# A change to a kernel

A Trainium2 kernel in raw Bass for eight cores. Each change is traced through the code before it is run; then its result is given, and at the end why.

## The inputs

From the reference program:

~~~python
kernel_name = 'mk_seq_preln_d1_jaxref_1024_ce47e1'
~~~

The reference program's inputs, by name, type and shape, before any split over the cores:

~~~text
L0_attn_x: float32 [16, 2048, 1024]
L0_attn_Wq: float32 [1024, 1024]
L0_attn_Wk: float32 [1024, 1024]
L0_attn_Wv: float32 [1024, 1024]
L0_attn_Wf1: float32 [1024, 128]
L0_attn_Wf2: float32 [128, 1024]
L0_attn_Wbeta: float32 [1024, 8]
L0_attn_Wog1: float32 [1024, 128]
L0_attn_Wog2: float32 [128, 1024]
L0_attn_norm_w: float32 [1024]
L0_attn_Wo: float32 [1024, 1024]
L0_ffn_w1: float32 [1024, 4096]
L0_ffn_b1: float32 [4096]
L0_ffn_w2: float32 [4096, 1024]
L0_ffn_b2: float32 [1024]
~~~

## The kernel

This version passes the check below. Parts that the changes do not touch are left out, as marked.

~~~python
import numpy as np
import ml_dtypes
from contextlib import ExitStack
import concourse.bass as bass
import concourse.mybir as mybir
from concourse.bass_utils import run_bass_kernel_spmd
F32 = mybir.dt.float32
BF16 = mybir.dt.bfloat16
AF = mybir.ActivationFunctionType
ALU = mybir.AluOpType
BF = ml_dtypes.bfloat16
AX = mybir.AxisListType.X
BATCH, NCORES, SEQ, D, H, HD = 16, 8, 2048, 1024, 8, 128
C, MACRO, FFN = 64, 256, 4096
# ... lines 15 to 20 left out
U = 32
# ... lines 22 to 26 left out
def build_program():
# ... lines 28 to 32 left out
    wbf = {nm: nc.dram_tensor(f"wbf_{nm}", [128, 8 * D], BF16, kind="Internal")
           for nm in ("Wq", "Wk", "Wv", "Wo")}
    for nm, shp in (("w1", [D, FFN]), ("w2", [FFN, D])):
        wbf[nm] = nc.dram_tensor(f"wbf_{nm}", shp, BF16, kind="Internal")
# ... lines 37 to 42 left out
    rowpick = np.zeros((128, 8), dtype=BF)
    for hh in range(8):
        rowpick[hh, hh] = 1.0
        rowpick[32 + hh, hh] = 1.0
    c_rowpick = nc.inline_tensor(rowpick, name="c_rowpick")
    keep = np.ones((128, 8, C + 1), dtype=BF)
    keep[:, :, 0] = 0.0
    c_keep = nc.inline_tensor(keep.reshape(128, 8 * (C + 1)), name="c_keep")
    tosteps = np.zeros((128, 256), dtype=np.float32)
    for i in range(128):
# ... lines 53 to 58 stand in the diff
            return cx.enter_context(nc.sbuf_tensor(name, shape, dt))
        def sem(name):
            return ctx.enter_context(nc.semaphore(name))
        PS = [ctx.enter_context(nc.psum_tensor(f"PB{i}", [128, 512], F32)) for i in range(8)]
        ident = sb(ctx, "ident", [128, 128], BF16)
        W1q = [sb(ctx, f"W1_bf{i}", [128, 8 * D], BF16) for i in range(4)]
        e_w1 = [sem(f"e_w1_{i}") for i in range(4)]
# ... lines 66 to 68 left out
        bank_full = [sem(f"bank_full{i}") for i in range(8)]
        bank_read = [sem(f"bank_read{i}") for i in range(8)]
        RING_D, RING_C = (0, 1, 2), (3, 4, 5, 6, 7)
        USE, fills, turns = {}, [0] * 8, {}
        def next_bank(ring, *key):
            turn = turns.get(ring, 0)
            turns[ring] = turn + 1
            b = ring[turn % len(ring)]
            fills[b] += 1
            USE[key] = (b, fills[b])
            return b, fills[b]
        def valid(m):
            return 0 <= m < NMA
        d_const, d_small, d_x = sem("d_const"), sem("d_small"), sem("d_x")
        d_wa, d_wb, d_nw = sem("d_wa"), sem("d_wb"), sem("d_nw")
        d_wq0, d_wk0, d_wv0 = sem("d_wq0"), sem("d_wk0"), sem("d_wv0")
        d_wqs, d_wks, d_wos = sem("d_wqs"), sem("d_wks"), sem("d_wos")
        d_stage = [sem("d_stage0"), sem("d_stage1")]
        d_wvs, d_ffn, d_vh = sem("d_wvs"), sem("d_ffn"), sem("d_vh")
        d_x2 = [sem("d_x2a"), sem("d_x2b")]
        a_ln, a_sq, a_lam, a_e, a_dc, a_rv = (sem(n) for n in (
            "a_ln", "a_sq", "a_lam", "a_e", "a_dc", "a_rv"))
        a_s0b, a_ysq, a_rms, a_sp, a_z = (sem(n) for n in ("a_s0b", "a_ysq", "a_rms", "a_sp", "a_z"))
        v_set, v_wo, v_ln, v_xn, v_cmp, v_lm, v_el = (sem(n) for n in (
# ... lines 93 to 98 stand in the diff
            WA = W1q[0]
            WB = sb(ca, "WB", [128, 8 * D], BF16)
# ... lines 101 to 107 left out
            rowpick = sb(ca, "rowpick", [128, 8], BF16)
            keep = sb(ca, "keep", [128, 8 * (C + 1)], BF16)
            onescol = sb(ca, "onescol", [128, 1], BF16)
# ... lines 111 to 116 stand in the diff
            lncol = sb(ca, "lncol", [128, 32])
            q = W1q[1][:, 2048:4096]
# ... lines 119 to 123 left out
            lam = sb(ca, "lam", [128, U * (C + 1)])
            NE = 2
            E = [sb(ca, f"E{i}", [128, 8 * (C + 1)]) for i in range(NE)]
            Bt = [W1q[3][:, 0:4096], sb(ca, "Bt1", [128, U * 128], BF16)]
            Kt = W1q[2][:, 4096:8192]
            qd = [W1q[3][:, 4096:6144], sb(ca, "qd1", [128, U * C], BF16)]
# ... lines 130 to 132 left out
            TT = sb(ca, "TT", [128, U * 128], BF16)
# ... lines 134 to 138 left out
            cTf = sb(ca, "cTf", [128, 1024])
            Tl = sb(ca, "Tl", [128, 1024])
            tmp = sb(ca, "tmp", [128, 256])
            R = sb(ca, "R", [128, 16 * 128], BF16)
            W = sb(ca, "W", [128, 16 * 128], BF16)
# ... lines 144 to 147 left out
            ssc = sb(ca, "ssc", [128, 16])
            tosteps = sb(ca, "tosteps", [128, 256])
# ... lines 150 to 156 stand in the diff
                return t.rearrange("p (u w) -> p u w", w=w)
            M3, TT3, Tn3 = un(Mb, 128), un(TT[:], 128), un(Tn[:], 96)
            TT4 = TT[:].rearrange("p (u b h c) -> p u b h c", b=2, h=2, c=32)
            cN3, cT3, cM3 = un(cNf[:], 32), un(cTf[:], 32), un(cmpN, 32)
            lam3 = un(lam[:], C + 1)
            S3 = un(S0f[:], 128)
            S3b = un(S0b[:], 128)
# ... lines 164 to 252 left out
            def pe_v(e, d, i):
                s, j = i // 2, i % 2
                if i == 0:
                    if d == 0:
                        e.wait_ge(d_wv0, 16)
                    else:
                        e.wait_ge(d_wa, 32 * d)
                b, n = next_bank(RING_D, "v", d, i)
                e.wait_ge(bank_read[b], n - 1)
                for kk in range(8):
                    t = e.matmul(PS[b][:], lnT[:, kk * MACRO + s * 128:kk * MACRO + (s + 1) * 128],
                                 WA[:, kk * D + j * 512:kk * D + (j + 1) * 512],
                                 start=(kk == 0), stop=(kk == 7))
                t.then_inc(bank_full[b], 1)
# ... lines 267 to 286 left out
            def pe_steps(e, d):
                b, n = next_bank(RING_D, "cs", d)
                e.wait_ge(bank_read[b], n - 1)
                e.wait_ge(v_c, 3 * (d + 1))
                for c in range(2):
# ... lines 292 to 305 stand in the diff
                    if hp == 0:
                        e.wait_ge(v_sp, 2 * m + 2)
                        e.wait_ge(a_sp, 2 * m + 1)
                elif nm == "Z2":
                    ub, un_ = USE["U1", m, hp]
                    e.wait_ge(bank_read[ub], un_)
                    if hp == 0:
                        e.wait_ge(a_sp, 2 * m + 2)
                else:
                    zb, zn = USE["Z2", m, hp]
                    e.wait_ge(bank_read[zb], zn)
                    e.wait_ge(v_t21, 4 * m + hp + 1)
                for i in range(8):
                    u = 8 * hp + i
                    o = slice(i * 64, (i + 1) * 64)
                    if nm == "Z1":
                        t = e.matmul(PS[b][:, o], Mb[:, u * 128:(u + 1) * 128], TT4[:, u, :, 1, :],
                                     start=True, stop=True)
                    elif nm == "Z2":
                        t = e.matmul(PS[b][:, o], Mb[64:128, u * 128:(u + 1) * 128],
                                     TT[64:128, u * 128 + 64:(u + 1) * 128], start=True, stop=True)
                    else:
                        t = e.matmul(PS[b][0:96, o], Tn[:, u * 96:(u + 1) * 96],
                                     R[:, u * 64:(u + 1) * 64], start=True, stop=True)
                t.then_inc(bank_full[b], 1)
# ... lines 331 to 344 left out
            def pe_W(e, m, c):
                if c == 0:
                    e.wait_ge(d_vh, 64 * (m + 1))
                for g in range(4):
                    b, n = next_bank(RING_C, "W", m, c, g)
                    e.wait_ge(bank_read[b], n - 1)
                    rb, rn = USE["R", m, c, g]
# ... lines 352 to 395 left out
            def pe_lt(e, m):
                e.wait_ge(v_xn, 2 * (m + 1))
                for g in range(2):
# ... lines 399 to 401 left out
                    for i in range(8):
                        kk, s = 4 * g + i // 2, i % 2
                        t = e.transpose(psb(b)[:, i * 128:(i + 1) * 128],
                                        xn[:, s * D + kk * 128:s * D + (kk + 1) * 128], IDB)
                    t.then_inc(bank_full[b], 1)
            def pe_rs(e, m):
                b, n = next_bank(RING_C, "rs", m)
                e.wait_ge(bank_read[b], n - 1)
                for h in range(8):
                    e.wait_ge(a_ysq, 4 * m + h // 2 + 1)
# ... lines 412 to 418 stand in the diff
                    e.wait_ge(bank_read[b], n - 1)
                    for h2 in range(2):
                        h = 2 * hp + h2
                        t = e.matmul(PS[b][:, h2 * 256:(h2 + 1) * 256],
# ... lines 423 to 428 stand in the diff
                    e.wait_ge(bank_read[yb], yn_)
                for i in range(4):
                    s, j = i // 2, i % 2
                    b, n = next_bank(RING_D, "wo", m, i)
                    e.wait_ge(bank_read[b], n - 1)
                    for h in range(8):
                        t = e.matmul(PS[b][:], y[:, h * MACRO + s * 128:h * MACRO + (s + 1) * 128],
                                     WB[:, h * D + j * 512:h * D + (j + 1) * 512],
# ... lines 437 to 451 stand in the diff
                        for hp in range(4):
                            pe_merge(e, m, "U1", hp)
                    if vd:
                        pe_qk(e, d, "q", 1)
                    if vm:
                        for hp in range(4):
                            pe_merge(e, m, "Z2", hp)
                    if vd:
# ... lines 460 to 483 left out
                    if vm:
                        pe_W(e, m, 1)
                        pe_SO(e, m, 1)
                    if vn:
                        pe_Kt(e, n)
                    if vd:
                        pe_ss(e, d)
                        pe_fo(e, d)
# ... lines 492 to 506 stand in the diff
                e.wait_ge(d_x, 16 * (m + 1))
                for s in range(2):
                    for half in range(2):
                        c0 = s * D + half * 512
                        e.bn_stats(lncol[:, 12 * s + 6 * half:12 * s + 6 * half + 6],
# ... lines 512 to 515 left out
            def dve_norm(e, m):
                e.wait_ge(a_ln, 2 * (m + 1))
                if m:
# ... lines 519 to 525 stand in the diff
                                    ALU.subtract, ALU.mult).then_inc(v_xn, 1)
            def dve_lt(e, m):
                for g in range(2):
                    b, n = USE["lt", m, g]
                    e.wait_ge(bank_full[b], n)
                    e.tensor_copy(lnT[:, g * 1024:(g + 1) * 1024], psb(b)).then_inc(bank_read[b], 1)
            def dve_M(e, n):
                sb_, sn = USE["cs", n]
                e.wait_ge(bank_read[sb_], sn)
                for i in range(8):
                    b, f = USE["M", n, i]
                    e.wait_ge(bank_full[b], f)
                    if n:
                        zb, zn = USE["Z2", n - 1, i // 2]
                        e.wait_ge(bank_full[zb], zn)
# ... lines 541 to 543 left out
                    e.tensor_tensor(M3[:, u:u + 4, :], un(PS[b][:], 128), cb, ALU.mult).then_inc(bank_read[b], 1)
            def dve_mul(e, n, hp):
                us = slice(hp * 1024, (hp + 1) * 1024)
                ks = k[:, hp * 512:(hp + 1) * 512].rearrange("p (u t) -> p u t", t=C)
                k2 = ks.unsqueeze(3).broadcast_to((128, 8, C, 2))
# ... lines 549 to 554 left out
                if n == 1 and hp == 0:
                    e.wait_ge(d_wos, 48)
# ... lines 557 to 562 left out
                e.tensor_tensor(Bt[n % 2][:, us].rearrange("p (u t s) -> p u t s", t=C, s=2), k2,
                                two_steps(Em, 0, C), ALU.mult).then_inc(v_mul, 1)
                e.tensor_tensor(un(qd[n % 2][:, hp * 512:(hp + 1) * 512], C),
                                un(q[:, hp * 512:(hp + 1) * 512], C),
                                un(Em[:], C + 1)[:, :, 1:C + 1], ALU.mult).then_inc(v_mul, 1)
            def dve_Aq(e, n, hp):
# ... lines 569 to 574 left out
                e.tensor_tensor(un(Aq[:, hp * 512:(hp + 1) * 512], C), un(PS[b][:], C), mb,
                                ALU.mult).then_inc(bank_read[b], 1)
            def dve_compact(e, n):
# ... lines 578 to 580 left out
                if n:
                    e.wait_ge(a_sp, 2 * n)
                for b in range(4):
                    r = slice(32 * b, 32 * b + 32)
                    e.tensor_copy(cM3[r, :, :], M3[r, :, 32 * b:32 * b + 32]).then_inc(v_cmp, 1)
                e.wait_ge(v_cmp, 4 * (n + 1))
# ... lines 587 to 629 stand in the diff
                e.wait_ge(a_lam, 8 * d + 2 * hp + 2)
                e.tensor_tensor_scan(lam[:, sl], keep[:], lam[:, sl], 0.0, ALU.mult,
                                     ALU.add).then_inc(v_scan, 1)
# ... lines 633 to 639 left out
            def dve_c(e, d):
                eb, en = USE["be", d]
                e.wait_ge(bank_read[eb], en)
                e.tensor_scalar(ceb[:, 0:16], ceb[:, 0:16], 1.0, None, ALU.add).then_inc(v_c, 1)
# ... lines 644 to 647 left out
                e.scalar_tensor_tensor(ceb[:, 16:32], ssc[:], EPS_K, ceb[:, 0:16],
                                       ALU.add, ALU.mult).then_inc(v_ss, 1)
# ... lines 650 to 652 left out
                e.tensor_scalar(ceb[:, 16:32], ceb[:, 16:32], -2.0, None, ALU.mult).then_inc(v_c, 1)
# ... lines 654 to 659 left out
            def dve_merge(e, m, half):
                for hp in (2 * half, 2 * half + 1):
# ... lines 662 to 666 left out
                    e.tensor_copy(TT3[64:96, us, 96:128], p3[64:96, :, 32:64]).then_inc(bank_read[b], 1)
                    e.wait_ge(bank_read[b], n)
                    e.transpose(Tn3[32:64, us, 0:32], TT3[0:32, us, 32:64]).then_inc(v_t21, 1)
            def dve_R(e, m, c):
                p = 32 * (m % 3)
                for g in range(4):
                    b, n = USE["R", m, c, g]
                    e.wait_ge(bank_full[b], n)
                    if c == 0:
                        zb, zn = USE["U2", m, g]
                    else:
                        zb, zn = USE["W", m, 0, g]
                    e.wait_ge(bank_full[zb], zn)
                    cb = cc[:, p + 8 * g + c:p + 8 * g + 8:2].unsqueeze(2).broadcast_to((128, 4, 128))
                    e.tensor_tensor(un(R[:, g * 512:(g + 1) * 512], 128), un(PS[b][:], 128), cb,
                                    ALU.mult).then_inc(bank_read[b], 1)
            def dve_SO(e, m, c):
                for g in range(4):
                    b, n = USE["S", m, c, g]
                    e.wait_ge(bank_full[b], n)
                    if m or c:
                        e.wait_ge(g_dec, 4 * (2 * m + c - 1) + g + 1)
                    ss = S0f[:, g * 512:(g + 1) * 512]
                    e.tensor_tensor(ss, PS[b][:], ss, ALU.add).then_inc(bank_read[b], 1)
                    if g % 2:
                        half = g // 2
# ... lines 693 to 698 stand in the diff
                                ob, on = USE["wo", m - 1, 3]
                                e.wait_ge(bank_full[ob], on)
                        ya = y[:].rearrange("p (a c t) -> p a c t", c=2, t=C)[:, 8 * half:8 * half + 8, c, :]
                        ga = gate[:].rearrange("p (a c t) -> p a c t", c=2, t=C)[:, 8 * half:8 * half + 8, c, :]
                        e.scalar_tensor_tensor(ya, ga, 1.0, un(PS[b][:], C), ALU.add,
                                               ALU.mult).then_inc(bank_read[b], 1)
            def dve_hl(e, m):
# ... lines 706 to 709 left out
                else:
                    e.wait_ge(g_set, 5)
# ... lines 712 to 714 left out
            def dve_bc(e, m, hp):
                b, n = USE["bc", m, hp]
                e.wait_ge(bank_full[b], n)
                e.wait_ge(a_ysq, 4 * (m + 1))
                yh = y[:, hp * 512:(hp + 1) * 512]
                e.tensor_tensor(yh, PS[b][:], yh, ALU.mult).then_inc(bank_read[b], 1)
            def dve_wo(e):
                e.wait_ge(d_nw, 16)
                for kp in range(4):
# ... lines 724 to 730 stand in the diff
                e.wait_ge(v_wo, 4)
                e.memset(S0f[:], 0.0)
                e.memset(S0b[:], 0.0).then_inc(v_set, 1)
            def dve_a(e):
# ... lines 735 to 742 left out
                for it in range(-2, NMA):
                    m, n, d = it, it + 1, it + 2
                    vm, vn, vd, vl = valid(m), valid(n), valid(d), valid(it + 3)
# ... lines 746 to 751 left out
                    if vn:
                        dve_mul(e, n, 1)
                    if vm:
                        dve_merge(e, m, 1)
                    if vn:
                        dve_mul(e, n, 2)
# ... lines 758 to 778 stand in the diff
                        dve_hl(e, m)
# ... lines 780 to 808 stand in the diff
                e.wait_ge(a_ln, 2 * m + 1)
                if m:
# ... lines 811 to 867 left out
            def act_f2(e, d, hp):
                b, n = USE["f2", d, hp]
                e.wait_ge(bank_full[b], n)
                if d == 0 and hp == 0:
                    e.wait_ge(g_set, 1)
                l3 = lam3[:, 8 * hp:8 * hp + 8, 1:C + 1]
                e.activation(l3, un(PS[b][:], C), AF.Exp, scale=-1.0).then_inc(bank_read[b], 1)
# ... lines 875 to 885 left out
            def act_e(e, d, idx):
                hp, j = idx // 2, 8 * d + idx
                e.wait_ge(v_scan, 4 * d + hp + 1)
                if j >= NE:
                    jm, jh = (j - NE) // 8, (j - NE) % 8 // 2
                    if idx % 2:
                        e.wait_ge(g_mul, 4 * jm + jh + 1)
                    else:
                        e.wait_ge(v_mul, 8 * jm + 2 * jh + 2)
                e.activation(E[j % NE][:], lam[:, hp * 520:(hp + 1) * 520], AF.Exp,
                             scale=1.0 if idx % 2 else -1.0).then_inc(a_e, 1)
# ... lines 897 to 903 left out
            def act_clear(e, m):
                b, n = USE["U2", m, 3]
                e.wait_ge(bank_full[b], n)
                b, n = USE["W", m, 1, 3]
                e.wait_ge(bank_full[b], n)
                z3 = zcol[:].unsqueeze(2)
                e.copy(Tn3[32:64, :, 0:32], z3[32:64].broadcast_to((32, U, 32))).then_inc(a_z, 1)
                e.copy(TT3[0:32, :, 32:64], z3[0:32].broadcast_to((32, U, 32))).then_inc(a_z, 1)
# ... lines 912 to 918 stand in the diff
                    else:
# ... lines 920 to 930 stand in the diff
                    t = e.copy(dst[r, :, 32 * b:32 * b + 32], src[r, :, :])
                t.then_inc(a_sp, 1)
            def act_merge(e, m, nm, hp):
                b, n = USE[nm, m, hp]
                e.wait_ge(bank_full[b], n)
                if nm == "U2":
# ... lines 937 to 947 stand in the diff
                    e.copy(R[:, hp * 512:(hp + 1) * 512], PS[b][:]).then_inc(bank_read[b], 1)
            def act_W(e, m, c, g):
                b, n = USE["W", m, c, g]
                e.wait_ge(bank_full[b], n)
                if m or c:
                    pm, pc = (m, 0) if c else (m - 1, 1)
                    for key in (("S", pm, pc, g), ("O", pm, pc, g // 2)):
                        rb, rn = USE[key]
                        e.wait_ge(bank_full[rb], rn)
# ... lines 957 to 959 left out
                e.copy(W[:, g * 512:(g + 1) * 512], PS[b][:]).then_inc(bank_read[b], 1)
# ... lines 961 to 990 left out
            def act_out(e, m, i):
                b, n = USE["wo", m, i]
                e.wait_ge(bank_full[b], n)
                if i < 2:
# ... lines 995 to 1000 stand in the diff
            def act_a(e):
                e.wait_ge(v_set, 1)
                act_ln(e, 0)
# ... lines 1004 to 1020 stand in the diff
                            act_merge(e, m, "Z2", hp)
                    if vn:
                        act_e(e, n, 6)
                        act_e(e, n, 7)
                        act_dc(e, n)
                    if vm:
# ... lines 1027 to 1036 left out
                    for c in range(2):
# ... lines 1038 to 1044 left out
                        if vd:
                            act_k(e, d, 2 + c)
                    for hp in range(4):
                        if vn:
                            act_Kt(e, n, hp)
                        if vm:
# ... lines 1051 to 1056 stand in the diff
                    if vm:
                        act_rms(e, m)
                    if vd:
                        act_be(e, d)
# ... lines 1061 to 1069 stand in the diff
                us = slice(hp * 1024, (hp + 1) * 1024)
                ks = k[:, hp * 512:(hp + 1) * 512].rearrange("p (u t) -> p u t", t=C)
                k2 = ks.unsqueeze(3).broadcast_to((128, 8, C, 2))
# ... lines 1073 to 1079 left out
                e.tensor_tensor(Kt[:, us].rearrange("p (u t s) -> p u t s", t=C, s=2), k2,
                                two_steps(E[j % NE], 0, C), ALU.mult).then_inc(g_mul, 1)
            def pool_state(e, m, c):
# ... lines 1083 to 1086 left out
                for g in (1, 3):
# ... lines 1088 to 1091 left out
                    e.tensor_tensor(S3b[:, 4 * g:4 * g + 4, :], S3[:, 4 * g:4 * g + 4, :], dc(g),
                                    ALU.mult).then_inc(g_s0b, 1)
                for g in range(4):
# ... lines 1095 to 1099 left out
                    e.tensor_tensor(s3, s3, dc(g), ALU.mult).then_inc(g_dec, 1)
            def pool_v(e, d):
# ... lines 1102 to 1105 left out
                for s in range(2):
# ... lines 1107 to 1109 left out
                    v3 = un(v[:, s * D:(s + 1) * D], 128)
                    e.tensor_tensor(v3, v3, rv[:, p + 8 * s:p + 8 * s + 8].unsqueeze(2).broadcast_to((128, 8, 128)),
# ... lines 1112 to 1118 stand in the diff
            def pool_a(e):
                for dst, nm in ((WA, "Wq"), (WB, "Wk")):
                    e.dma_start(dst[:].rearrange("p (k j) -> p k j", k=8),
                                wh[nm].ap().rearrange("(k p) j -> p k j", p=128)
                                ).then_inc(d_wq0 if nm == "Wq" else d_wk0, 16)
                for dst, nm, w in ((Wf1, "Wf1", HD), (Wog1, "Wog1", HD), (Wbe, "Wbeta", H)):
                    e.dma_start(dst[:].rearrange("p (k j) -> p k j", k=8),
                                wh[nm].ap().rearrange("(k p) j -> p k j", p=128)).then_inc(d_small, 16)
                for dst, nm in ((Wf2, "Wf2"), (Wog2, "Wog2")):
                    e.dma_start(dst[:], wh[nm].ap()).then_inc(d_small, 16)
# ... lines 1129 to 1134 stand in the diff
                e.wait_ge(bank_full[b], n)
                e.wait_ge(d_wqs, 16)
                e.dma_start(WA[:].rearrange("p (k j) -> p k j", k=8),
                            wh["Wv"].ap().rearrange("(k p) j -> p k j", p=128)).then_inc(d_wv0, 16)
                for it in range(-2, NMA):
                    m, n, d = it, it + 1, it + 2
                    vm, vn, vd = valid(m), valid(n), valid(d)
                    if it in (2, 5):
                        nm = "w1" if it == 2 else "w2"
                        e.dma_start(wbf[nm].ap(), wh[nm].ap()).then_inc(d_ffn, 16)
# ... lines 1145 to 1159 left out
            def sp_vh(e, n):
# ... lines 1161 to 1164 left out
                else:
                    e.wait_ge(g_set, 5)
# ... lines 1167 to 1176 left out
            def sp_w1(e):
                l = NMA - 1
                e.wait_ge(d_ffn, 32)
                for p in range(4):
# ... lines 1181 to 1190 left out
                    else:
                        keys = (("ss", l), ("R", l - 1, 1, 3), ("O", l - 1, 1, 1))
                    for key in keys:
                        b, n = USE[key]
                        e.wait_ge(bank_full[b], n)
                    e.dma_start(W1q[p][:].rearrange("p (k j) -> p k j", k=8),
                                wbf["w1"].ap()[:, p * 1024:(p + 1) * 1024].rearrange("(k p) j -> p k j", p=128)
                                ).then_inc(e_w1[p], 16)
# ... lines 1199 to 1205 stand in the diff
                sp_x(e, 1)
                e.wait_ge(d_wq0, 16)
                e.dma_start(wbf["Wq"].ap(), WA[:]).then_inc(d_wqs, 16)
                e.wait_ge(d_wk0, 16)
                e.dma_start(wbf["Wk"].ap(), WB[:]).then_inc(d_wks, 16)
                e.wait_ge(d_wv0, 16)
                e.dma_start(wbf["Wv"].ap(), WA[:]).then_inc(d_wvs, 16)
# ... lines 1213 to 1215 left out
                e.dma_start(WA[:], wbf["Wq"].ap()).then_inc(d_wa, 16)
# ... lines 1217 to 1219 left out
                for it in range(-1, NMA):
                    m, n, d = it, it + 1, it + 2
                    vm, vn, vd = valid(m), valid(n), valid(d)
                    if m == NMA - 1:
                        sp_w1(e)
                    if vd:
                        b, f = USE["q", d, 3]
                        e.wait_ge(bank_full[b], f)
                        e.dma_start(WA[:], wbf["Wv"].ap()).then_inc(d_wa, 16)
                    if vm and vd:
                        b, f = USE["k", d, 3]
                        e.wait_ge(bank_full[b], f)
                        if it == 0:
                            e.wait_ge(d_wks, 16)
                            e.wait_ge(d_wos, 48)
                        e.dma_start(WB[:], wbf["Wo"].ap()).then_inc(d_wb, 16)
                    if vn:
                        sp_vh(e, n)
                    if it == -1:
                        for kp in range(2, 4):
# ... lines 1240 to 1247 stand in the diff
                        e.dma_start(WA[:], wbf["Wq"].ap()).then_inc(d_wa, 16)
                    if valid(it + 4):
                        sp_x(e, it + 4)
                    if vm:
# ... lines 1252 to 1257 left out
                        if valid(it + 3):
                            b, f = USE["wo", m, 3]
                            e.wait_ge(bank_full[b], f)
                            e.dma_start(WB[:], wbf["Wk"].ap()).then_inc(d_wb, 16)
# ... lines 1262 to 1267 left out
        with ExitStack() as cb:
# ... lines 1269 to 1284 left out
            e_x = [sem(f"e_x{i}") for i in range(NX)]
            e_o = [sem(f"e_o{i}") for i in range(NX)]
            e_w = [sem(f"e_w{i}") for i in range(8)]
            e_b, e_c = sem("e_b"), sem("e_c")
            q_b, q_lt, q_h, q_y = (sem(n) for n in ("q_b", "q_lt", "q_h", "q_y"))
            u_set, u_b, u_ln, u_xn, u_lt, u_y = (sem(n) for n in ("u_set", "u_b", "u_ln", "u_xn", "u_lt", "u_y"))
# ... lines 1291 to 1402 left out
            def pe_ltb(e, m, g):
# ... lines 1404 to 1407 left out
                for i in range(8):
                    kk, s = 4 * g + i // 2, i % 2
# ... lines 1410 to 1484 left out
~~~

## The check

Each version is built for the chip and then run in the instruction-level simulator with its race detector on. The run must end, and the outputs must be finite and agree with the reference within bounds. A version can fail by a data race, a semaphore race, a deadlock, NaN or inf, wrong values, a read of memory that it has not written, or a refusal by the build. The simulator fills memory that was never written with NaN and refuses most reads of bytes that still belong to an earlier tile.

## Change 1, to the kernel above

~~~diff
--- before.py
+++ after.py
@@ -53,6 +53,10 @@
         tosteps[i // 2, i] = 1.0
         tosteps[64 + i // 2, 128 + i] = 1.0
     c_tosteps = nc.inline_tensor(tosteps, name="c_tosteps")
+    halves = np.zeros((128, 5), dtype=np.float32)
+    for i in range(128):
+        halves[i, i // 32 if i % 32 < 16 else 4] = 1.0
+    c_halves = nc.inline_tensor(halves, name="c_halves")
     c_ident32 = nc.inline_tensor(np.eye(32, dtype=np.float32), name="c_ident32")
     with ExitStack() as ctx:
         def sb(cx, name, shape, dt=F32):
@@ -93,6 +97,7 @@
             "v_set", "v_wo", "v_ln", "v_xn", "v_cmp", "v_lm", "v_el"))
         v_tr, v_sp, v_t21, v_scan, v_c, v_hl, v_ss, v_mul = (sem(n) for n in (
             "v_tr", "v_sp", "v_t21", "v_scan", "v_c", "v_hl", "v_ss", "v_mul"))
+        v_d16, v_n16, v_x21 = sem("v_d16"), sem("v_n16"), sem("v_x21")
         g_set, g_dec, g_s0b, g_v, g_t, g_mul = (sem(n) for n in (
             "g_set", "g_dec", "g_s0b", "g_v", "g_t", "g_mul"))
         with ExitStack() as ca:
@@ -111,6 +116,7 @@
             nw = sb(ca, "nw", [128, 8])
             epsc = sb(ca, "epsc", [128, 4])
             zcol = sb(ca, "zcol", [128, 1])
+            halves = sb(ca, "halves", [128, 5])
             xs = W1q[2][:, 0:4096].bitcast(F32)
             cNf = sb(ca, "cNf", [128, 1024])
             lnT = W1q[1][:, 0:2048]
@@ -150,7 +156,8 @@
             dcol = sb(ca, "dcol", [128, 96])
             rv = sb(ca, "rv", [128, 32])
             Mb = Mx[:].bitcast(BF16)
-            xn = cNf[:].bitcast(BF16)
+            xn = R[:]
+            cNb = tmp[:].bitcast(BF16)
             cmpN, Lm = cTf[:].bitcast(BF16)[:, 0:1024], cTf[:].bitcast(BF16)[:, 1024:2048]
             po = W[:].bitcast(F32)
             def un(t, w):
@@ -292,14 +299,37 @@
                     t = e.matmul(PS[b][:, c * 16:(c + 1) * 16], tosteps[:, c * 128:(c + 1) * 128],
                                  ceb[:, 16:32], start=True, stop=True)
                 t.then_inc(bank_full[b], 1)
+            def pe_Z16(e, n):
+                e.wait_ge(v_d16, n + 1)
+                if n:
+                    e.wait_ge(a_z, 3 * n)
+                for hp in range(4):
+                    b, f = next_bank(RING_C, "Z0", n, hp)
+                    e.wait_ge(bank_read[b], f - 1)
+                    for i in range(8):
+                        u = 8 * hp + i
+                        t = e.matmul(PS[b][:, i * 64:(i + 1) * 64], Mb[:, u * 128:(u + 1) * 128],
+                                     TT[:, u * 128:(u + 1) * 128].rearrange("p (b c) -> p b c", c=32)[:, :, 16:32],
+                                     start=True, stop=True)
+                    t.then_inc(bank_full[b], 1)
+            def pe_V16(e, n):
+                e.wait_ge(v_n16, n + 1)
+                b, f = next_bank(RING_C, "V0", n)
+                e.wait_ge(bank_read[b], f - 1)
+                for hp in range(4):
+                    zb, zn = USE["Z0", n, hp]
+                    e.wait_ge(bank_read[zb], zn)
+                for u in range(U):
+                    t = e.matmul(PS[b][:, u * 16:(u + 1) * 16],
+                                 (R, W)[u // 16][:, u % 16 * 128:(u % 16 + 1) * 128],
+                                 cNb[:, u * 16:(u + 1) * 16], start=True, stop=True)
+                t.then_inc(bank_full[b], 1)
             def pe_merge(e, m, nm, hp):
                 b, n = next_bank(RING_C, nm, m, hp)
                 e.wait_ge(bank_read[b], n - 1)
                 if nm == "Z1":
                     if hp == 0:
                         e.wait_ge(v_sp, 2 * m + 1)
-                        if m:
-                            e.wait_ge(a_z, 3 * m)
                 elif nm == "U1":
                     zb, zn = USE["Z1", m, hp]
                     e.wait_ge(bank_read[zb], zn)
@@ -412,7 +442,7 @@
                     t = e.matmul(PS[b][:, 0:MACRO], rowsum[:, 127 - h:255 - h],
                                  R[:, h * MACRO:(h + 1) * MACRO], start=(h == 0), stop=(h == 7))
                 t.then_inc(bank_full[b], 1)
-            def pe_out(e, m):
+            def pe_bc(e, m):
                 e.wait_ge(v_hl, 2 * (m + 1))
                 for hp in range(4):
                     b, n = next_bank(RING_D, "bc", m, hp)
@@ -423,6 +453,7 @@
                                      rowpick[:, h:h + 1].broadcast_to((128, 128)), RR[:],
                                      start=True, stop=True)
                     t.then_inc(bank_full[b], 1)
+            def pe_wo(e, m):
                 e.wait_ge(d_wb, 16 * (2 * min(m, NMA - 3) + 1))
                 for hp in range(4):
                     yb, yn_ = USE["bc", m, hp]
@@ -437,15 +468,12 @@
                                      start=(h == 0), stop=(h == 7))
                     t.then_inc(bank_full[b], 1)
             def pe_a(e):
-                e.wait_ge(d_const, 16 * 6)
+                e.wait_ge(d_const, 16 * 7)
                 e.wait_ge(v_set, 2)
                 pe_lt(e, 0)
                 for it in range(-2, NMA):
                     m, n, d = it, it + 1, it + 2
                     vm, vn, vd = valid(m), valid(n), valid(d)
-                    if vm:
-                        for hp in range(4):
-                            pe_merge(e, m, "Z1", hp)
                     if vd:
                         pe_qk(e, d, "q", 0)
                     if vm:
@@ -492,15 +520,26 @@
                     if vm:
                         pe_rs(e, m)
                     if vd:
-                        for i in range(4):
+                        for i in range(3):
                             pe_v(e, d, i)
+                    if vn:
+                        pe_Z16(e, n)
+                    if vd:
+                        pe_v(e, d, 3)
                         pe_be(e, d)
                         for hp in range(4):
                             pe_f2(e, d, hp)
+                    if vn:
+                        pe_V16(e, n)
                     if valid(it + 3):
                         pe_lt(e, it + 3)
                     if vm:
-                        pe_out(e, m)
+                        pe_bc(e, m)
+                    if vn:
+                        for hp in range(4):
+                            pe_merge(e, n, "Z1", hp)
+                    if vm:
+                        pe_wo(e, m)
                     if vd:
                         pe_steps(e, d)
             def dve_stats(e, m):
@@ -519,7 +558,11 @@
                     b, n = USE["lt", m - 1, 1]
                     e.wait_ge(bank_full[b], n)
                 if valid(m - 3):
-                    e.wait_ge(a_sp, 2 * (m - 3) + 1)
+                    b, n = USE["rs", m - 3]
+                    e.wait_ge(bank_full[b], n)
+                if valid(m - 2):
+                    b, n = USE["V0", m - 2]
+                    e.wait_ge(bank_full[b], n)
                 for s in range(2):
                     e.tensor_scalar(xn[:, s * D:(s + 1) * D], xs[:, s * D:(s + 1) * D],
                                     lncol[:, 24 + 2 * s:25 + 2 * s], lncol[:, 30 + s:31 + s],
@@ -587,43 +630,77 @@
                 e.transpose(Lm, cmpN.rearrange("p (u j) -> p j u", u=U)).then_inc(v_lm, 1)
                 e.wait_ge(v_lm, n + 1)
                 e.wait_ge(g_t, 2 * (n + 1))
+            def pairs(a, off, c, i):
+                return bass.AP(a.tensor, a.offset + off, [list(a.ap[0]), [16 * 33, 2], c, i])
             def elim(e, n, lo, hi):
-                T3 = Tl[:].rearrange("p (c i) -> p c i", c=32)
                 for j in range(lo, hi):
-                    nr = 31 - j
-                    t3 = tmp[:, 0:(j + 1) * nr].rearrange("p (c i) -> p c i", c=j + 1)
-                    lj = Lm[:, 32 * j + j + 1:32 * j + 32].unsqueeze(1).broadcast_to((128, j + 1, nr))
-                    tj = T3[:, 0:j + 1, j:j + 1].broadcast_to((128, j + 1, nr))
+                    w, nr = j + 1, 15 - j
+                    t3 = tmp[:, 0:2 * w * nr].rearrange("p (h c i) -> p h c i", h=2, c=w)
+                    lj = pairs(Lm, 32 * j + j + 1, [0, w], [1, nr])
+                    tj = pairs(Tl[:], j, [32, w], [0, nr])
+                    ti = pairs(Tl[:], j + 1, [32, w], [1, nr])
                     if j:
-                        e.wait_ge(v_el, 62 * n + 2 * j)
+                        e.wait_ge(v_el, 30 * n + 2 * j)
                     e.tensor_tensor(t3, tj, lj, ALU.mult).then_inc(v_el, 1)
-                    e.wait_ge(v_el, 62 * n + 2 * j + 1)
-                    e.tensor_tensor(T3[:, 0:j + 1, j + 1:32], T3[:, 0:j + 1, j + 1:32], t3,
-                                    ALU.add).then_inc(v_el, 1)
+                    e.wait_ge(v_el, 30 * n + 2 * j + 1)
+                    e.tensor_tensor(ti, ti, t3, ALU.add).then_inc(v_el, 1)
             def dve_lanes_out(e, n):
-                e.wait_ge(v_el, 62 * (n + 1))
+                e.wait_ge(v_el, 30 * (n + 1))
                 e.transpose(cTf[:].rearrange("p (u i) -> p i u", u=U),
                             Tl[:].rearrange("p (c i) -> p i c", c=32)).then_inc(v_tr, 1)
-                if valid(n + 2):
-                    b, f = USE["lt", n + 2, 1]
-                    e.wait_ge(bank_full[b], f)
+                if n:
+                    e.wait_ge(a_sp, 2 * n - 1)
                 e.transpose(cNf[:].rearrange("p (u j) -> p j u", u=U), Tl[:]).then_inc(v_tr, 1)
-                e.wait_ge(v_tr, 2 * n + 1)
+                e.wait_ge(v_tr, 3 * n + 1)
                 if n:
                     b, f = USE["W", n - 1, 1, 3]
                     e.wait_ge(bank_full[b], f)
                 else:
                     e.wait_ge(g_set, 6)
-                for b in (1, 3):
+                for b in range(4):
                     r = slice(32 * b, 32 * b + 32)
-                    t = e.tensor_copy(TT3[r, :, 32 * b:32 * b + 32], cT3[r, :, :])
-                t.then_inc(v_sp, 1)
-                e.wait_ge(v_tr, 2 * n + 2)
+                    t = e.tensor_copy(TT3[r, :, 32 * b + 16:32 * b + 32], cT3[r, :, 16:32])
+                t.then_inc(v_d16, 1)
+                e.wait_ge(v_tr, 3 * n + 2)
+                e.tensor_copy(un(cNb, 16), cN3[:, :, 0:16]).then_inc(v_n16, 1)
+            def dve_Z16(e, n):
+                if valid(n + 1):
+                    b, f = USE["lt", n + 1, 1]
+                    e.wait_ge(bank_full[b], f)
+                if n:
+                    b, f = USE["rs", n - 1]
+                    e.wait_ge(bank_full[b], f)
+                    for key in (("S", n - 1, 1, 3), ("O", n - 1, 1, 1)):
+                        b, f = USE[key]
+                        e.wait_ge(bank_full[b], f)
+                hb = halves[:, 0:4].unsqueeze(1).unsqueeze(3).broadcast_to((128, 8, 4, 16))
+                for hp in range(4):
+                    b, f = USE["Z0", n, hp]
+                    e.wait_ge(bank_full[b], f)
+                    z = (R, W)[hp // 2][:].rearrange("p (u b c) -> p u b c", b=4, c=32)
+                    e.tensor_tensor(z[:, hp % 2 * 8:hp % 2 * 8 + 8, :, 16:32],
+                                    PS[b][:].rearrange("p (u b c) -> p u b c", b=4, c=16), hb,
+                                    ALU.mult).then_inc(bank_read[b], 1)
+            def dve_x21(e, n):
+                b, f = USE["V0", n]
+                e.wait_ge(bank_full[b], f)
+                e.wait_ge(v_tr, 3 * n + 2)
+                c21 = cN3[:, :, 0:16]
+                e.scalar_tensor_tensor(c21, un(PS[b][:], 16), halves[:, 4:5], c21, ALU.mult,
+                                       ALU.add).then_inc(bank_read[b], 1)
+                e.wait_ge(bank_read[b], f)
+                e.wait_ge(v_d16, n + 1)
+                e.transpose(cTf[:], cNf[:]).then_inc(v_tr, 1)
                 if n:
                     b, f = USE["U2", n - 1, 3]
                     e.wait_ge(bank_full[b], f)
                 else:
                     e.wait_ge(g_set, 5)
+                e.wait_ge(v_tr, 3 * n + 3)
+                for b in (1, 3):
+                    r = slice(32 * b, 32 * b + 32)
+                    t = e.tensor_copy(TT3[r, :, 32 * b:32 * b + 32], cT3[r, :, :])
+                t.then_inc(v_sp, 1)
                 e.tensor_copy(Tn3[0:32, :, 0:32], cN3[0:32, :, :]).then_inc(v_sp, 1)
             def dve_scan(e, d, hp):
                 sl = slice(hp * 8 * (C + 1), (hp + 1) * 8 * (C + 1))
@@ -693,6 +770,8 @@
                         b, n = USE["O", m, c, half]
                         e.wait_ge(bank_full[b], n)
                         if c == 0 and half == 0:
+                            if m == 0:
+                                e.wait_ge(d_wos, 48)
                             gb, gn = USE["gt", m, 3]
                             e.wait_ge(bank_read[gb], gn)
                             if m:
@@ -724,7 +803,7 @@
                     e.wait_ge(d_stage[kp % 2], 16 * (kp // 2 + 1))
                     for k2 in range(2):
                         kk = 2 * kp + k2
-                        dst = Bt[1][:, kk * D:(kk + 1) * D] if kk < 4 else (R, W)[kk // 2 - 2][:, k2 * D:(k2 + 1) * D]
+                        dst = Bt[1][:, kk * D:(kk + 1) * D] if kk < 4 else (y, qd[1])[kk // 2 - 2][:, k2 * D:(k2 + 1) * D]
                         t = e.tensor_scalar(dst, (S0f if kp % 2 == 0 else gate)[:, k2 * D:(k2 + 1) * D],
                                             nw[:, kk:kk + 1], 0.5, ALU.mult, ALU.mult)
                     t.then_inc(v_wo, 1)
@@ -758,21 +837,22 @@
                         dve_mul(e, n, 3)
                         dve_M(e, n)
                         dve_compact(e, n)
-                    if vm:
-                        dve_R(e, m, 0)
-                    if vn:
-                        elim(e, n, 0, 3)
-                    if vm:
-                        dve_SO(e, m, 0)
-                        dve_R(e, m, 1)
-                        dve_SO(e, m, 1)
+                    for c in range(2):
+                        if vm:
+                            dve_R(e, m, c)
+                        if vn:
+                            elim(e, n, 3 * c, 3 * c + 3)
+                        if vm:
+                            dve_SO(e, m, c)
                     if vn:
                         for hp in range(4):
                             dve_Aq(e, n, hp)
                     if vd:
                         dve_ss(e, d)
                     if vn:
-                        elim(e, n, 3, 17)
+                        elim(e, n, 6, 15)
+                        dve_lanes_out(e, n)
+                        dve_Z16(e, n)
                     if it == -1:
                         dve_wo(e)
                     if vm:
@@ -780,29 +860,17 @@
                     if vl:
                         dve_norm(e, it + 3)
                     if vn:
-                        elim(e, n, 17, 19)
+                        dve_x21(e, n)
                     if vl:
                         dve_lt(e, it + 3)
-                    for half in range(2):
-                        if vm:
-                            dve_bc(e, m, 2 * half)
-                            dve_bc(e, m, 2 * half + 1)
-                        if vn and half == 0:
-                            elim(e, n, 19, 22)
-                    for half in range(2):
-                        if vd:
-                            dve_scan(e, d, 2 * half)
-                            dve_scan(e, d, 2 * half + 1)
-                        if vn and half == 0:
-                            elim(e, n, 22, 26)
-                    if vd:
+                    if vm:
+                        for hp in range(4):
+                            dve_bc(e, m, hp)
+                    if vd:
+                        for hp in range(4):
+                            dve_scan(e, d, hp)
                         dve_c(e, d)
-                    if vn:
-                        elim(e, n, 26, 31)
-                    if vd:
                         dve_steps(e, d)
-                    if vn:
-                        dve_lanes_out(e, n)
             def act_ln(e, m):
                 e.wait_ge(v_ln, 6 * (m + 1))
                 e.activation(lncol[:, 28:30], lncol[:, 25:29:2], AF.Ln, bias=epsc[:, 0:1]).then_inc(a_ln, 1)
@@ -912,7 +980,8 @@
                 e.copy(TT3[0:96, :, 96:128], z3[0:96].broadcast_to((96, U, 32))).then_inc(a_z, 1)
             def act_spread_T(e, n, which):
                 if which == "n":
-                    e.wait_ge(v_tr, 2 * n + 2)
+                    b, f = USE["V0", n]
+                    e.wait_ge(bank_read[b], f)
                     if n:
                         b, f = USE["U2", n - 1, 3]
                         e.wait_ge(bank_full[b], f)
@@ -920,11 +989,10 @@
                         e.wait_ge(g_set, 5)
                     dst, src, blocks = Tn3, cN3, (1, 2)
                 else:
-                    if n:
-                        b, f = USE["W", n - 1, 1, 3]
+                    e.wait_ge(v_tr, 3 * n + 3)
+                    for hp in range(4):
+                        b, f = USE["Z0", n, hp]
                         e.wait_ge(bank_full[b], f)
-                    else:
-                        e.wait_ge(g_set, 6)
                     dst, src, blocks = TT3, cT3, (2, 0)
                 for b in blocks:
                     r = slice(32 * b, 32 * b + 32)
@@ -937,11 +1005,12 @@
                     e.copy(TT3[0:64, 8 * hp:8 * hp + 8, 64:128],
                            un(PS[b][:], 64)[0:64, :, :]).then_inc(bank_read[b], 1)
                 else:
-                    if nm == "Z1" and hp == 0 and m == 0:
-                        e.wait_ge(d_wos, 48)
-                    if nm == "Z1" and hp == 0 and m:
-                        rb, rn = USE["rs", m - 1]
+                    if nm == "Z1" and hp == 0:
+                        rb, rn = USE["V0", m]
                         e.wait_ge(bank_full[rb], rn)
+                        if valid(m + 2):
+                            rb, rn = USE["lt", m + 2, 1]
+                            e.wait_ge(bank_full[rb], rn)
                     if nm == "Z2":
                         ub, un_ = USE["U1", m, hp]
                         e.wait_ge(bank_full[ub], un_)
@@ -995,6 +1064,9 @@
                     for key in (("S", m, 1, 2 * i), ("S", m, 1, 2 * i + 1), ("O", m, 1, i)):
                         rb, rn = USE[key]
                         e.wait_ge(bank_full[rb], rn)
+                    if valid(m + 1):
+                        rb, rn = USE["V0", m + 1]
+                        e.wait_ge(bank_full[rb], rn)
                 else:
                     e.wait_ge(d_x2[i % 2], 16 * (2 * m + 1))
                 e.copy(po[:, (i % 2) * 512:(i % 2 + 1) * 512], PS[b][:]).then_inc(bank_read[b], 1)
@@ -1004,17 +1076,8 @@
                 for it in range(-2, NMA):
                     m, n, d = it, it + 1, it + 2
                     vm, vn, vd = valid(m), valid(n), valid(d)
-                    if vm:
-                        act_spread_T(e, m, "n")
                     if vn:
-                        act_e(e, n, 0)
-                        act_e(e, n, 1)
-                    if vm:
-                        for hp in range(4):
-                            act_merge(e, m, "Z1", hp)
-                        act_spread_T(e, m, "t")
-                    if vn:
-                        for idx in range(2, 6):
+                        for idx in range(6):
                             act_e(e, n, idx)
                     if vm:
                         for hp in range(4):
@@ -1051,6 +1114,9 @@
                             act_ysq(e, m, hp)
                     if vd:
                         act_fo(e, d)
+                    if vm and valid(m + 1):
+                        act_clear(e, m)
+                    if vd:
                         act_v(e, d)
                     if valid(it + 3):
                         act_ln(e, it + 3)
@@ -1061,9 +1127,12 @@
                         for hp in range(4):
                             act_f2(e, d, hp)
                         act_rv(e, d)
-                    if vm:
-                        if valid(m + 1):
-                            act_clear(e, m)
+                    if vn:
+                        act_spread_T(e, n, "n")
+                        act_spread_T(e, n, "t")
+                        for hp in range(4):
+                            act_merge(e, n, "Z1", hp)
+                    if vm:
                         for i in range(4):
                             act_out(e, m, i)
             def pool_mul(e, n, hp):
@@ -1112,7 +1181,7 @@
                                     ALU.mult).then_inc(g_v, 1)
             def pool_lane_init(e, n):
                 if n:
-                    e.wait_ge(v_tr, 2 * n)
+                    e.wait_ge(v_tr, 3 * n - 1)
                 e.memset(Tl[:], 0.0).then_inc(g_t, 1)
                 e.wait_ge(g_t, 2 * n + 1)
                 e.memset(Tl[:, 0:1024:33], 1.0).then_inc(g_t, 1)
@@ -1129,6 +1198,7 @@
                 e.memset(lam3[:, :, 0:1], 0.0).then_inc(g_set, 1)
                 e.memset(Tn[:], 0.0)
                 e.memset(RR[:], 0.0)
+                e.memset(W[:], 0.0)
                 e.memset(Vh[:], 0.0).then_inc(g_set, 4)
                 e.memset(TT[:], 0.0).then_inc(g_set, 1)
                 b, n = USE["q", 0, 3]
@@ -1199,7 +1269,7 @@
             def sync_a(e):
                 sp_x(e, 0)
                 for dst, src in ((ident, c_ident), (mask, c_mask), (rowsum, c_rowsum),
-                                 (rowpick, c_rowpick), (keep, c_keep), (tosteps, c_tosteps)):
+                                 (rowpick, c_rowpick), (keep, c_keep), (tosteps, c_tosteps), (halves, c_halves)):
                     e.dma_start(dst[:], src.ap()).then_inc(d_const, 16)
                 e.dma_start(nw[:], wh["norm_w"].ap().rearrange("(k p) -> p k", p=128),
                             allow_slow_non_contiguous=True).then_inc(d_nw, 16)
@@ -1240,8 +1310,8 @@
                             sp_wo(e, kp)
                         e.wait_ge(v_wo, 4)
                         e.dma_start(wbf["Wo"].ap()[:, 0:4 * D], Bt[1][:]).then_inc(d_wos, 16)
-                        e.dma_start(wbf["Wo"].ap()[:, 4 * D:6 * D], R[:]).then_inc(d_wos, 16)
-                        e.dma_start(wbf["Wo"].ap()[:, 6 * D:8 * D], W[:]).then_inc(d_wos, 16)
+                        e.dma_start(wbf["Wo"].ap()[:, 4 * D:6 * D], y[:]).then_inc(d_wos, 16)
+                        e.dma_start(wbf["Wo"].ap()[:, 6 * D:8 * D], qd[1][:]).then_inc(d_wos, 16)
                     if valid(d + 1):
                         b, f = USE["v", d, 3]
                         e.wait_ge(bank_full[b], f)
~~~

### Trace

1. Hunks in order.
 - `halves` [128,5] fp32: constant, SBUF tile, one more DMA on `d_const` (PE now waits 16*7).
 - New semaphores `v_d16`, `v_n16`, `v_x21` (the last is unused in the diff).
 - `xn` moves from `cNf` to `R`; `cNb` is `tmp` viewed as bf16.
 - New `pe_Z16` (four RING_C banks) and `pe_V16` (one). `Z1` loses its `a_z` wait and moves to the iteration's tail; `pe_out` splits into `pe_bc` and `pe_wo`.
 - `dve_norm` gets new waits. `elim` works on two 16-blocks at once. `dve_lanes_out` is rewritten; `dve_Z16` and `dve_x21` are new.
 - The Wo staging moves from `R`, `W` to `y`, `qd[1]`.
 - ACT spread, clear, Z1 and out get new waits and places. Pool gets `memset(W)` and a new `v_tr` count.

2. Does `elim` address the right elements? Step 16*33 = 528 takes Lm's 32j+j+1 to 32(j+16)+(j+16)+1, and Tl's (c=0, i=j) to (16, j+16). The second block's rows run to j+17+(14-j) = 31, so no overrun. Scratch 2(j+1)(15-j) peaks at 128 of 256. Each AP has partition plus three free dims, the same rank as the printed `Bt` product. Increments per n: 15*2 = 30. Trips 0:3, 3:6, 6:15 cover 15; j=14 waits 30n+28 and 30n+29, and lanes_out waits 30(n+1). The counts hold.

3. Is `tmp` safe as `cNb`? It needs 32*16 = 512 bf16 = 1024 bytes, exactly `tmp`. It is written after `v_el` 30(n+1), so the last add has finished reading. `pe_V16` waits `v_n16` n+1. The next overwrite is `elim(n+1)` at j=0, after `dve_x21(n)` waited on V0's `bank_full`. Ordered on both sides.

4. `v_tr` now counts three per n: cTf at 3n+1, cNf at 3n+2, the second cTf at 3n+3. Pool's `3*n - 1` equals 3(n-1)+2, which covers both reads of Tl. For n=1 that is 2, right. The `cNf` overwrite waits `a_sp` 2n-1, the "n" spread of n-1, which ACT issues before "t". `dve_compact` waits `a_sp` 2n before it reuses cTf.

5. Mathematics of the merge. Z0[p,(b,c)] sums M[k,p]·TT[k,32b+16+c]; the mask `halves[:, 0:4]` keeps p in block b's first half. V0[i,j] sums z[p,i]·cN[p,j], that is T22·L21·T11. `halves[:, 4:5]` keeps i%32 >= 16. It adds, as `elim` does.

 Stale TT: `act_clear` leaves columns 64:96, rows 0:64 uncleared, and Z0 block 2 reads them. For kept p in 64..79 the stale k is below 64, so M[k,p] lies above the diagonal. The printed code shows no mask that makes it zero; lines 541 to 543 are left out. Rows 96:128 of those columns get no printed write after the TT memset.

6. Can the unwritten columns 0:16 of `R` and `W` carry NaN into V0, where 0·NaN survives the mask?
 - `dve_Z16` writes only 16:32 of each 32-column block, and the matmul loads all 128 columns.
 - W: `act_out` puts fp32 `po` there, whose low halves read as bf16 could be NaN. But `act_W(m)` rewrites all four 512-column groups before `dve_Z16(n)`, which waits for S and O of n-1. At n=0 nothing has used W, since the Wo staging left it, and `e.memset(W[:], 0.0)` precedes the `g_set` increments. `dve_lanes_out(0)` waits `g_set` 6. Each Q7 core takes its instructions in order, so Vh's completion covers W's memset.
 - R: at n=0 it holds xn(1), both halves written; later `act_ysq` values.
 All finite.

7. R's life in a middle trip, it=3, n=4: rs(3) reads; `dve_Z16(4)` waits rs(3) and lt(5,1), then writes; V0(4) reads after the Z0 `bank_read`s; `dve_norm(6)` waits V0(4) and writes; lt(6) reads; ACT's Z1 merge waits V0(4) and lt(6,1), then writes; U2 reads at it=4; `dve_R` waits U2 per group. At it=-2, norm(1) waits lt(0,1). On the last trips `valid(m + 2)` is false and V0 alone suffices. W: `act_out` with i<2 waits V0(m+1) before writing `po`. No gap found.

8. TT and Tn. DVE's diagonal writes wait W(n-1,1,3); ACT's "t" spread waits all Z0 fills before rewriting columns 16:32 of blocks 0 and 2. DVE's blocks 1 and 3 come after V0, which TensorE completes after Z0. Z1 dropped `a_z` 3m, but `pe_Z16` waits `a_z` 3n earlier on the same queue. `act_clear` gives three increments, so 3n after clear(n-1).

9. Same-engine read after write in `dve_x21`: the STT increments `bank_read`, then `e.wait_ge(bank_read[b], f)` precedes the transpose, and `v_tr` 3n+3 precedes the TT copies. The Trainium skill says a VectorE instruction may take at most one tensor input from PSUM; here only V0 is in PSUM. In `dve_Z16` likewise.

10. Does anything wait in a circle? PE tail: v0-2, Z16, v3, be, f2, V16, lt, bc, Z1, wo, steps. DVE: lanes_out, Z16, hl, norm, x21, lt, bc, scan. ACT: clear, v, ln, rms, be, f2, spreads, Z1, out.
 - Z16 needs lanes_out and clear; clear now precedes `act_v`, so v3 (which needs v0 read) is not in a loop with it.
 - rs and four Z0 fill RING_C; if `be` takes rs's bank it needs `act_rms`, which follows `act_v` and needs only v3.
 - norm needs V0, V0 needs f2 issued, and `act_f2` does not need norm.
 - Z1 on a bank used by lt needs `dve_lt`, already past x21. wo 3 needs `act_out` 0, after the Z1 merges that PE issued earlier.
 The rings of be, f2 and lt are left out, but either ring leaves this order acyclic.

11. First trip, staging. `dve_wo` follows `dve_Z16(0)`, which needs pe_v(1,0..2), hence `d_wa` 32, issued by SP before its `v_wo` wait. `y` and `qd[1]` are 2048 columns. `dve_mul` n=1 waits `d_wos` 48 before writing qd[1], and `dve_SO(0)` now waits 48 before y. y's declaration is left out; it feeds a matmul beside bf16 `WB`, which agrees with bf16.

12. `halves` is read by DVE only after a Z0 fill, and PE waited `d_const` 112 = 7 DMAs. Its data is 20 bytes per partition. Z0 and V0 outputs are 512 fp32 columns, one bank; each matmul starts its own columns and none accumulates, so cleared bits do no harm.

13. Weighing: no certain fault is met. The riskiest access is `pe_V16` loading partly unwritten `R` and `W` columns, closed by `e.memset(W[:], 0.0)` and the full `act_W` rewrite. What remains is left-out code (whether M is masked, y's placement) and bf16 rounding in the new merge. The forecast is a pass.

Verdict before the run: it passes the check (chance of passing: 82 in 100).

### Result

The version passed the check.

## Why change 1 passed

A near version read memory that it had not written, or went out of bounds:

~~~text
RuntimeError: Attempt to read data for sbuf tensor W (id: 49) accessed memory that's partially uninitialized
~~~

From that version to this one:

~~~diff
--- before.py
+++ after.py
@@ -1199,4 +1199,5 @@
                 e.memset(Tn[:], 0.0)
                 e.memset(RR[:], 0.0)
+                e.memset(W[:], 0.0)
                 e.memset(Vh[:], 0.0).then_inc(g_set, 4)
                 e.memset(TT[:], 0.0).then_inc(g_set, 1)
~~~

It holds because every byte of `W` that `pe_V16` loads has been written. That matmul takes all 128 columns of each unit, `(R, W)[u // 16][:, u % 16 * 128:(u % 16 + 1) * 128]`, while `dve_Z16` fills only columns `16:32` of each 32-column block. On the first trip nothing else has written `W`: `act_W` and `act_out` need a valid m, and the Wo staging moved to `(y, qd[1])`.

The near version lacks only `e.memset(W[:], 0.0)`, and its message names `W` as "partially uninitialized". The reader it met is likely that first matmul on `W`; the message names no instruction. The kernel before the change had no such load.

The line is also ordered. The memset stands before `e.memset(Vh[:], 0.0).then_inc(g_set, 4)`, and the Trainium skill calls each Q7 core strict FIFO. `dve_lanes_out(0)` waits `g_set` 6 = 1 + 4 + 1, and `v_n16` then releases `pe_V16`. Later trips read what `act_W` rewrote. `R` already holds xn(1).

Zeroing matters for values too: `halves[:, 4:5]` multiplies the unwanted output rows by 0, which would not remove a NaN. The deciding rule, no read of unwritten bytes, comes from the check and the message.

The trace in hindsight. The forecast was right. Step 6 decided it: it asked about columns 0:16 of `R` and `W`, and closed the question with the memset and its `g_set` order, the line the near version lacks. Step 6 says the memset precedes the `g_set` increments, but the first of them, on the `lam3` memset, stands before it, and the order rests on the later two. Step 10 rested on left-out lines for the rings of be, f2 and lt, and step 5 for whether M is masked and for the remaining TT writes. The pass settles these doubts for the simulator: no deadlock, and no value out of bounds on the check's inputs. It says nothing of them on a chip (not run).

To carry over. When a new matmul loads whole blocks of a buffer that its producer fills only in part, and the same change moves an earlier full writer of that buffer elsewhere, check who writes the remaining columns before the first trip.
